# A change to a kernel

A Trainium2 kernel in raw Bass for eight cores. Each change is traced through the code before it is run; then its result is given, and at the end why.

## The inputs

From the reference program:

~~~python
kernel_name = 'mk_cond_resid_d1_seqx_r4_a0b8fd'
_drawn_inputs = setup_inputs
def setup_inputs(seed: int=0):
    np.random.seed(seed)
    _w = jnp.asarray
    def _rec_inputs():
        import jax
        import jax.numpy as jnp
        _rk = jax.random.key(seed)
        x = -0.000125 + 0.9999 * jax.random.normal(jax.random.fold_in(_rk, 1), (32, 256, 256), jnp.float32)
        _lenS = 256 - jax.random.randint(jax.random.fold_in(_rk, 7), (32,), 0, max(1, 256 // 4) + 1, jnp.int32)
        _lenS2 = 256 - jax.random.randint(jax.random.fold_in(_rk, 8), (32,), 0, max(1, 256 // 4) + 1, jnp.int32)
        cond_1024 = -0.00493535 + 1.00056 * jax.random.normal(jax.random.fold_in(_rk, 11), (32, 256), jnp.float32)
        return (x, cond_1024)
    x, cond_1024 = _rec_inputs()
    def _L0_cond_setup():
        import jax, jax.numpy as jnp
        import numpy as np
        import math
        N, T, D, H = (64, 128, 256, 256)
        key = jax.random.key(seed)
        k1, k2, k3, k4 = jax.random.split(key, 4)
        x = jax.random.normal(k1, (N, T, D), dtype=jnp.float32)
        h0 = jax.random.normal(k2, (N, H), dtype=jnp.float32)
        Wx = jax.random.normal(k3, (D, 4 * H), dtype=jnp.float32) / math.sqrt(D)
        Wh = jax.random.normal(k4, (H, 4 * H), dtype=jnp.float32) / math.sqrt(H)
        b = jnp.zeros((4 * H,), dtype=jnp.float32)
        return {'x': x, 'h0': h0, 'Wx': Wx, 'Wh': Wh, 'b': b}
    _L0_cond_all = _L0_cond_setup()
    _L0_cond_in = {k: v for k, v in _L0_cond_all.items() if k in ('Wx', 'Wh', 'b')}
    del _L0_cond_all
    return {'x': x, 'cond_1024': cond_1024, 'L0_cond_Wx': _L0_cond_in['Wx'], 'L0_cond_Wh': _L0_cond_in['Wh'], 'L0_cond_b': _L0_cond_in['b']}
def setup_inputs(seed=0):
    import zlib
    import numpy as np
    out = dict(_drawn_inputs(seed))
    spreads = {'L0_cond_b': (0.0, 0.1)}
    factors = {'cond_1024': 4.679}
    for name, (base, spread) in spreads.items():
        noise = np.random.default_rng([zlib.crc32(name.encode()), seed]).standard_normal(out[name].shape)
        drawn = base * np.exp(spread * noise) if base else spread * noise
        out[name] = jnp.asarray(drawn.astype(out[name].dtype))
    for name, factor in factors.items():
        out[name] = (out[name] * factor).astype(out[name].dtype)
    return out
~~~

## The kernel

This version passes the check below. Parts that the changes do not touch are left out, as marked.

~~~python
from contextlib import ExitStack, contextmanager
import concourse.bass as bass
from concourse import mybir
F32 = mybir.dt.float32
F16 = mybir.dt.float16
BF16 = mybir.dt.bfloat16
F32R = mybir.dt.float32r
I32 = mybir.dt.int32
ACT = mybir.ActivationFunctionType
ALU = mybir.AluOpType
AX_X = mybir.AxisListType.X
CORES = 8
P = 128
B, T, D, H = 32, 256, 256, 256
GATES = 4
ROWS = B // CORES
SEGMENTS = 16
SEG_LEN = T // SEGMENTS
COLS = SEGMENTS * ROWS
BLOCKS = H // P
REGIONS = GATES * BLOCKS
GATE_I, GATE_F, GATE_O, GATE_G = range(GATES)
ORDER = tuple((gate, m) for m in range(BLOCKS) for gate in (GATE_I, GATE_F, GATE_G)) + ((GATE_O, 0), (GATE_O, 1))
R_IFG = (range(0, 3), range(3, 6))
R_O = range(6, 8)
PARTS = 3
HALF = SEG_LEN // 2
BANKS = 8
GATE_BANKS = 3
TILE_BANKS = BANKS - GATE_BANKS
# ... lines 31 to 40 stand in the diff
H_SCALE = 2.0 ** 14
X_SCALE = 2.0 ** 7
W_TOP = 2.0 ** 14
W_LEAST = 2.0 ** -20
# ... lines 45 to 47 left out
DELTA_CHUNK = 4
DELTA_CHUNKS = SEG_LEN // DELTA_CHUNK
AHEAD = 3
PLAN = [(HALF + AHEAD, SEG_LEN), (0, 3 * SEG_LEN // 4), (0, 0), (0, 0)]
GENERAL = [(0, 0)] * SEGMENTS
COARSE_STEP, DIRECT_STEP, DELTA_STEP, GENERAL_STEP = range(4)
# ... lines 54 to 56 left out
        self.t, self.sweep, self.place = t, sweep, place
        self.kind = kind
# ... lines 59 to 66 left out
def steps_of(plan, t0, sweep0, general):
    flat = [(n, place) for n, (first, _) in enumerate(plan) for place in range(first, SEG_LEN)]
    steps = []
    for at, (n, place) in enumerate(flat):
        kind = GENERAL_STEP if general else COARSE_STEP if place < plan[n][1] else DELTA_STEP
        if kind == DELTA_STEP and any(before.coarse for before in steps[-DIRECT_STEPS:]):
            kind = DIRECT_STEP
        steps.append(Step(t0 + at, sweep0 + n, place, kind, place == plan[n][0] and sweep0 + n > 0, n == len(plan) - 1))
    for step, after in zip(steps, steps[1:]):
        step.fresh = after.kind in (COARSE_STEP, DIRECT_STEP)
    return steps
MAIN = steps_of(PLAN, 0, 0, False)
# ... lines 79 to 86 left out
HATS = [s for s in MAIN if not s.fresh and s.sweep < LAST_SWEEP]
for number, s in enumerate(HATS):
    s.hat_count = number + 1
for s in MAIN:
    s.hat_needed = max([u.hat_count for u in HATS if u.place == s.place and u.sweep < s.sweep], default=0)
FULL_FROM = {next(s.t for s in MAIN if not s.coarse): REGIONS,
             next(s.t for s in MAIN if not s.coarse and s.place < HALF): 2 * REGIONS}
WLO_PIECES = 8
W_PIECES = 2 * BLOCKS
CHUNK = 4
CHUNKS = SEG_LEN // CHUNK
TILES = [(half, r) for half in (1, 0) for r in range(REGIONS)]
# ... lines 99 to 113 stand in the diff
    return PRODUCTS[before:before + STEP_PRODUCTS[t]] if t < len(STEP_PRODUCTS) else []
def tiles_done(t):
    return [tile for tile, kind, k in (products_of(t - 1) if t > 0 else []) if (kind, k) == (KINDS[-1], BLOCKS - 1)]
# ... lines 117 to 123 stand in the diff
            return ctx.enter_context(nc.sbuf_tensor(name, shape, dt))
        def sem(name):
            return ctx.enter_context(nc.semaphore(name))
        wx_raw = sb("wx_raw", [P, BLOCKS, REGIONS, P])
        wx_hi = sb("wx_hi", [P, BLOCKS, REGIONS, P], F32R)
        wx_lo = sb("wx_lo", [P, BLOCKS, REGIONS, P], F32R)
        wh_raw = sb("wh_raw", [P, BLOCKS, REGIONS, P])
        wh_hi = sb("wh_hi", [P, BLOCKS, REGIONS, P], F16)
        wh_lo = sb("wh_lo", [P, BLOCKS, REGIONS, P], F16)
# ... lines 133 to 141 stand in the diff
        w_max = sb("w_max", [P, 1])
        row_pow2 = sb("row_pow2", [P, 1])
        top_pow2 = sb("top_pow2", [1, 1])
        w_pow2 = sb("w_pow2", [P, 1])
# ... lines 146 to 156 left out
        x_16 = sb("x_16", [P, BLOCKS, SEG_LEN, COLS], F16)
        x_hi = sb("x_hi", [P, BLOCKS, SEG_LEN, COLS], F32R)
        x_lo = sb("x_lo", [P, BLOCKS, SEG_LEN, COLS], F32R)
        xw_hi = sb("xw_hi", [P, SEG_LEN, REGIONS, COLS], F32R)
        xw_lo = sb("xw_lo", [P, SEG_LEN, REGIONS, COLS], F32R)
        y_sb = sb("y_sb", [P, SEG_LEN, BLOCKS, COLS])
        h_hi = sb("h_hi", [P, BLOCKS, ROWS + COLS], F16)
        h_lo = sb("h_lo", [P, BLOCKS, ROWS + COLS], F16)
        h_hat = sb("h_hat", [P, SEG_LEN, BLOCKS, ROWS + COLS], F16)
# ... lines 166 to 176 stand in the diff
        sig_o = sb("sig_o", [P, BLOCKS, COLS])
        tanh_c = sb("tanh_c", [P, BLOCKS, COLS])
        c_before = sb("c_before", [P, BLOCKS, COLS])
        apart = sb("apart", [P, 2, BLOCKS, COLS - ROWS])
# ... lines 181 to 186 left out
        table = sb("table", [1, 1])
        psum = ctx.enter_context(nc.psum_tensor("psum", [P, BANKS, BANK], F32))
        s_wx = [sem(f"wx{k}_loaded") for k in range(BLOCKS)]
# ... lines 190 to 197 stand in the diff
        s_zero = sem("states_zeroed")
        s_wmax = sem("w_max_ready")
        s_row = sem("row_powers_in_one_row")
# ... lines 201 to 204 left out
        s_wh16 = {e: sem(f"wh_16_by_{e}") for e in ("dve", "act")}
        s_x16 = [sem(f"x_16_{chunk}_ready") for chunk in range(CHUNKS)]
# ... lines 207 to 209 left out
        s_wxhi = {e: sem(f"wx_hi_by_{e}") for e in ("dve", "act")}
        s_wxlo = sem("wx_lo_ready")
# ... lines 212 to 221 left out
        s_tanh_g = [sem(f"tanh_g{m}_ready") for m in range(BLOCKS)]
        s_sig_if = [sem(f"sig_if{m}_ready") for m in range(BLOCKS)]
        s_sig_o = sem("sig_o_ready")
        s_tanh_c = [sem(f"tanh_c{m}_ready") for m in range(BLOCKS)]
        s_prod = [sem(f"prod{m}_ready") for m in range(BLOCKS)]
        s_c = [sem(f"c{m}_ready") for m in range(BLOCKS)]
        s_hi = [sem(f"h_or_delta{m}_ready") for m in range(BLOCKS)]
# ... lines 229 to 235 stand in the diff
        s_delta_max = sem("largest_delta_ready")
        s_check = sem("comparison_steps")
        s_count = sem("agreeing_partitions_counted")
# ... lines 239 to 241 left out
        def own(tile, m):
            return tile[:, m, ROWS:ROWS + COLS]
        def agrees_of(part):
            size = BLOCKS * (COLS - ROWS)
            return agrees[:, part * size:(part + 1) * size].rearrange("p (m c) -> p m c", m=BLOCKS)
        def gate_psum(s, bank):
            return psum[:, s.bank_set * GATE_BANKS + bank, 0:3 * COLS]
        def tile_psum(tile):
            return psum[:, tile_bank(tile)].rearrange("p (l c) -> p l c", c=COLS)
        def first_psum(r):
            return psum[:, GATE_BANKS + r // 2, r % 2 * (AHEAD + 1) * COLS:(r % 2 + 1) * (AHEAD + 1) * COLS]
        def first_gates_read(engine):
            for m in range(BLOCKS):
                engine.wait_ge(s_sig_if[m], 1)
                engine.wait_ge(s_tanh_g[m], 1)
# ... lines 257 to 263 left out
        def of_chunk(tile, chunk):
            return tile[:, :, chunk_places(chunk)]
        def x_of_chunk(chunk):
            return x_sb[:, chunk_places(chunk)].rearrange("p l k c -> p k l c")
        def gate_blocks(part):
            return slice(part * REGIONS // 2, (part + 1) * REGIONS // 2)
# ... lines 270 to 285 left out
        def _(sp):
            def store_all(y_before, stores_before):
                start = 0
                for end in STORE_ENDS:
                    sp.wait_ge(s_y, y_before + end)
                    sp.dma_start(out[:, start:end], y_sb[:, start:end]).then_inc(s_stored, 16)
                    start = end
                sp.wait_ge(s_stored, 16 * (stores_before + N_STORES))
            with general_path(sp, "sp"):
                store_all(SEG_LEN, N_STORES)
# ... lines 296 to 313 stand in the diff
        @block.gpsimd
        def _(pool):
            def run(steps):
                for s in steps:
                    h_of = h_f32[s.sweep % 2][:, s.place]
                    if s.last:
                        pool.wait_ge(s_h[0], s.h_count)
                        pool.wait_ge(s_h[1], s.h_count)
                        nc.gpsimd.tensor_tensor(y_sb[:, s.place], h_of, x_sb[:, s.place], ALU.add).then_inc(s_y, 1)
            with general_path(pool, "pool"):
                pool.wait_ge(s_stored, 16 * N_STORES)
                run(REST)
            nc.gpsimd.memset(h_hi[:].bitcast(I32), 0).then_inc(s_zero, 1)
            nc.gpsimd.memset(h_lo[:].bitcast(I32), 0).then_inc(s_zero, 1)
# ... lines 328 to 342 stand in the diff
            nc.gpsimd.tensor_scalar(h0_scaled[:, :], h0_sb[:, :], w_unscale[:, 0:1], None, ALU.mult).then_inc(s_h0, 1)
            pool.wait_ge(s_h0, 1)
            nc.gpsimd.tensor_copy(h0_parts[:, 0], h0_scaled[:, :]).then_inc(s_h0, 1)
            pool.wait_ge(s_h0, 2)
            nc.gpsimd.tensor_tensor(h0_rest[:, :], h0_scaled[:, :], h0_parts[:, 0], ALU.subtract).then_inc(s_h0, 1)
# ... lines 348 to 350 left out
            nc.gpsimd.tensor_tensor(h0_parts[:, 2], h0_rest[:, :], h0_parts[:, 1], ALU.subtract).then_inc(s_h0, 1)
            last_opens = next(s.t for s in MAIN if s.sweep == LAST_SWEEP)
            run(MAIN[:last_opens])
            for m in range(BLOCKS):
                pool.wait_ge(s_c[m], last_opens)
                nc.gpsimd.tensor_copy(c_before[:, m], own(c, m)).then_inc(s_before, 1)
            run(MAIN[last_opens:])
            leave_if_agreed(pool, "pool")
            pool.nop()
        @block.scalar
        def _(act):
            act.wait_ge(s_ones, 1)
# ... lines 363 to 369 stand in the diff
                act.wait_ge(s_tile, tile + 1)
                nc.scalar.activation(xw_hi[:, places(half), r], tile_psum(tile),
                                     ACT.Identity, bias=bias_sb[:, r:r + 1]).then_inc(s_xwhi, 1)
            def scale_x16(chunk):
                act.wait_ge(s_x[chunk], 16)
                nc.scalar.activation(of_chunk(x_16, chunk), x_of_chunk(chunk), ACT.Copy, scale=X_SCALE).then_inc(s_x16[chunk], 1)
            def cut_x(chunk):
                act.wait_ge(s_x[chunk], 16)
                nc.scalar.activation(of_chunk(x_hi, chunk), x_of_chunk(chunk), ACT.Copy).then_inc(s_xhi[chunk // 2], 1)
            def scale_wx16(k):
                act.wait_ge(s_wx[k], 16)
                nc.scalar.activation(wx_16[:, k, gate_blocks(1)], wx_raw[:, k, gate_blocks(1)], ACT.Copy,
                                     scale=X_SCALE).then_inc(s_wx16["act"], 1)
            def round_wh(k, part):
                act.wait_ge(s_wh[k][part], 16)
                nc.scalar.activation(wh_16[:, k, gate_blocks(part)], wh_raw[:, k, gate_blocks(part)], ACT.Copy).then_inc(s_wh16["act"], 1)
            def cut_wh(k, part):
                act.wait_ge(s_wh[k][part], 16)
                act.wait_ge(s_scale, 3)
                nc.scalar.activation(wh_hi[:, k, gate_blocks(part)], wh_raw[:, k, gate_blocks(part)], ACT.Copy,
                                     scale=w_scale[:, 0:1]).then_inc(s_whi, 1)
            unscale = act.alloc_register("unscale")
            def renew(s):
                for m in range(BLOCKS):
                    act.wait_ge(s_h[m], s.h_count)
                nc.scalar.activation(h_hat[:, s.place, :, ROWS:ROWS + COLS], h_f32[s.sweep % 2][:, s.place], ACT.Copy,
                                     scale=H_SCALE).then_inc(s_hat, 1)
            def run(steps):
                for s in steps:
                    t = s.t
                    scale = 1.0 / H_SCALE if s.coarse else unscale
                    for m in range(BLOCKS):
                        act.wait_ge(s_ifg[m], t)
                        nc.scalar.activation(sig_if[:, m].rearrange("p f c -> p (f c)"), gate_psum(s, m)[:, 0:2 * COLS],
                                             ACT.Sigmoid, scale=scale).then_inc(s_sig_if[m], 1)
                        nc.scalar.activation(tanh_g[:, m], gate_psum(s, m)[:, 2 * COLS:3 * COLS], ACT.Tanh,
                                             scale=scale).then_inc(s_tanh_g[m], 1)
                    act.wait_ge(s_o, t)
                    nc.scalar.activation(sig_o[:].rearrange("p m c -> p (m c)"), gate_psum(s, BLOCKS)[:, 0:2 * COLS],
                                         ACT.Sigmoid, scale=scale).then_inc(s_sig_o, 1)
                    for m in range(BLOCKS):
                        act.wait_ge(s_c[m], t + 1)
                        nc.scalar.activation(tanh_c[:, m], own(c, m), ACT.Tanh).then_inc(s_tanh_c[m], 1)
                    if t > 1 and t <= len(MAIN) and MAIN[t - 1].hat_count:
                        renew(MAIN[t - 1])
                    if t == 2:
                        scale_x16(0)
                    if t == 3:
                        cut_x(0)
                    if t == 4:
                        cut_x(1)
                    if t == 5:
# ... lines 422 to 458 stand in the diff
            act.nop()
        @block.tensor
        def _(pe):
            def keep_warm(count):
                for _ in range(count):
                    nc.tensor.matmul(psum[:, O_BANK, WARM_COLS], ones[:, 0:P], ones[:, WARM_COLS], start=True, stop=True, skip_group_check=True)
            def top_half(tile):
                return tile[:].bitcast(BF16).rearrange("p (n h) -> p h n", h=2)[:, 1]
            def product(to, weights, r, inputs, half, k, start=False):
                return nc.tensor.matmul(to, weights[:, k, r], inputs[:, k, places(half)], start=start, stop=False, skip_group_check=True)
# ... lines 469 to 473 left out
            def first_product(r, k):
                pe.wait_ge(s_x16[X16_CHUNKS[0]], 1)
# ... lines 476 to 481 left out
            def initial(tile, parts_and_weights):
                pe.wait_ge(s_h0, 2 + PARTS)
                for k in range(BLOCKS):
                    for parts, w in parts_and_weights:
                        for part in range(parts):
                            done = nc.tensor.matmul(tile_psum(tile)[:, 0, 0:ROWS], w[:, k, TILES[tile][1]],
                                                    h0_parts[:, part, k * ROWS:(k + 1) * ROWS], start=False, stop=False,
                                                    skip_group_check=True)
                return done
            def project(tile, kind, k):
                half, r = TILES[tile]
                if k == 0:
                    pe.wait_ge(s_wxhi["dve"], 1)
                    pe.wait_ge(s_wxhi["act"], 1)
                else:
                    pe.wait_ge(s_wxhi["dve"], 2)
                pe.wait_ge(s_xhi[half], 2)
                if kind == "hi":
                    if k == 0:
                        take_bank(tile)
                    done = product(tile_psum(tile), wx_hi, r, x_hi, half, k, start=(k == 0))
                elif kind == "lo":
# ... lines 504 to 510 stand in the diff
                        pe.wait_ge(s_whi, W_PIECES)
                        pe.wait_ge(s_wlo, WLO_PIECES)
                        done = initial(tile, ((PARTS, wh_hi), (PARTS - 1, wh_lo)))
                    done.then_inc(s_tile, 1)
            IFG0, IFG1, O = range(GATE_BANKS)
            def inject_coarse(s):
                if s.t == 1:
                    pe.wait_ge(s_bias_16, 2)
                    pe.wait_ge(s_wx16["dve"], BLOCKS)
                    pe.wait_ge(s_wx16["act"], BLOCKS)
                if s.t == 1 or s.place % CHUNK == 0:
                    pe.wait_ge(s_x16[s.place // CHUNK], 1)
                for bank in (IFG1, O, IFG0) if s.t - 1 in (ROW_STEP, TOP_STEP) else (IFG0, IFG1, O):
                    regions = (*R_IFG, R_O)[bank]
                    if s.t > 1:
                        pe.wait_ge(s_sig_o if regions is R_O else s_tanh_g[bank], s.t)
                    if s.t - 1 == ROW_STEP and bank == SCALE_BANK:
# ... lines 528 to 536 stand in the diff
                            pe.wait_ge(s_h0_coarse, 1)
                            for k in range(BLOCKS):
                                nc.tensor.matmul(to[:, 0:ROWS], wh_16[:, k, r], h0_coarse[:, k * ROWS:(k + 1) * ROWS], start=False, stop=False,
                                                 skip_group_check=True)
            def inject(s):
                if s.coarse:
                    inject_coarse(s)
                    return
                parts = ((eye_scaled, xw_hi), (eye_scaled, xw_lo))
                if s.t in FULL_FROM:
                    pe.wait_ge(s_eye, 1)
                    full_copied(pe, FULL_FROM[s.t])
                if s.kind == DELTA_STEP and MAIN[s.t - 1].hat_needed:
                    pe.wait_ge(s_hat, MAIN[s.t - 1].hat_needed)
                last_user = s.t - 2 if ALL_FULL + 2 <= s.t < len(MAIN) else s.t - 1
                for bank, regions in enumerate((*R_IFG, R_O)):
                    if s.t != ALL_FULL + 1:
                        pe.wait_ge(s_sig_o if regions is R_O else s_tanh_g[bank], last_user + 1)
                    for n, (eye_part, part) in enumerate(parts):
                        nc.tensor.matmul(gate_psum(s, bank)[:, 0:len(regions) * COLS], eye_part[:, :],
                                         part[:, s.place, regions[0]:regions[-1] + 1].rearrange("p r c -> p (r c)"),
                                         start=(n == 0), stop=False, skip_group_check=True)
                    if s.kind == DELTA_STEP:
                        for k in range(BLOCKS):
                            for weights in (wh_hi, wh_lo):
                                gates(s, bank, k, weights, h_hat[:, (s.place - 1) % SEG_LEN])
            def gates(s, bank, k, weights, state):
                first = 0 if s.opens else ROWS
                for at, r in enumerate((*R_IFG, R_O)[bank]):
                    done = nc.tensor.matmul(gate_psum(s, bank)[:, at * COLS:(at + 1) * COLS], weights[:, k, r], state[:, k, first:first + COLS],
                                            start=False, stop=False, skip_group_check=True)
                return done
            def recur(s, bank, k):
                if s.kind == DELTA_STEP:
                    return gates(s, bank, k, wh_hi, delta[:, (s.place - 1) % SEG_LEN])
                if s.coarse:
                    return gates(s, bank, k, wh_16, h_hat[:, (s.place - 1) % SEG_LEN])
                gates(s, bank, k, wh_hi, h_hat[:, (s.place - 1) % SEG_LEN])
                return gates(s, bank, k, wh_lo, h_hat[:, (s.place - 1) % SEG_LEN])
            def run(steps):
# ... lines 577 to 594 stand in the diff
                    if t == ROW_STEP:
                        row_of_powers(t)
                    if t == TOP_STEP:
                        largest_in_all_rows(t)
                    for tile, kind, k in products_of(t):
                        project(tile, kind, k)
                    if s is not MAIN[-1]:
                        inject(MAIN[t + 1])
            def high(s, bank, k):
                gates(s, bank, k, wh_hi, h_hi)
                return gates(s, bank, k, wh_lo, h_hi)
            def low(s, bank, k):
                return gates(s, bank, k, wh_hi, h_lo)
            def run_general(steps):
                for at, s in enumerate(steps):
# ... lines 610 to 616 left out
                    pe.wait_ge(s_lo[0], t - MAIN[-1].t)
                    low(s, IFG0, 0)
                    pe.wait_ge(s_lo[1], t - MAIN[-1].t)
# ... lines 620 to 622 left out
                    for k in range(BLOCKS):
                        high(s, O, k)
                        done = low(s, O, k)
                    done.then_inc(s_o, 1)
                    if at + 1 < len(steps):
                        inject(steps[at + 1])
            def row_of_powers(t):
                pe.wait_ge(s_tanh_g[0], t + 1)
                pe.wait_ge(s_eye_in, 16)
                pe.wait_ge(s_wmax, W_PIECES + 3)
                nc.tensor.matmul(psum[0:1, SCALE_BANK, ROW_COLS], top_half(row_pow2)[:, 0:1], top_half(eye_sb)[:, 0:P], start=True, stop=True,
                                 skip_group_check=True).then_inc(s_row, 1)
            def largest_in_all_rows(t):
                pe.wait_ge(s_tanh_g[0], t + 1)
                pe.wait_ge(s_row_max, 1)
                nc.tensor.matmul(psum[:, SCALE_BANK, TOP_COLS], ones[0:1, 0:P], top_half(top_pow2)[:, 0:1], start=True, stop=True,
                                 skip_group_check=True).then_inc(s_all_max, 1)
            pe.wait_ge(s_ones, 1)
            keep_warm(WARM_ENTRY)
            with general_path(pe, "pe"):
                inject(REST[0])
                run_general(REST)
            keep_warm(WARM_UP)
            for k in range(BLOCKS):
                for r in range(REGIONS):
# ... lines 648 to 658 stand in the diff
            pe.wait_ge(s_check, 8)
            nc.tensor.matmul(psum[0:1, 0, 0:2], all_agree[:, :], ones[:, 0:2], start=True, stop=True,
                             skip_group_check=True).then_inc(s_count, 1)
            leave_if_agreed(pe, "pe")
            pe.nop()
        @block.vector
# ... lines 665 to 670 stand in the diff
                                        ALU.subtract).then_inc(s_xlo[half], 1)
            def rest_wh(piece):
                k, part = divmod(piece, WLO_PIECES // BLOCKS)
                regions = slice(part * BLOCKS, (part + 1) * BLOCKS)
                dve.wait_ge(s_whi, 2 * k + part // 2 + 1)
                nc.vector.scalar_tensor_tensor(wh_lo[:, k, regions], wh_raw[:, k, regions], w_scale[:, 0:1], wh_hi[:, k, regions],
                                               ALU.mult, ALU.subtract).then_inc(s_wlo, 1)
            def rest_tile(tile):
                half, r = TILES[tile]
                dve.wait_ge(s_xwhi, tile + 1)
                nc.vector.scalar_tensor_tensor(xw_lo[:, places(half), r], tile_psum(tile), bias_sb[:, r:r + 1],
                                               xw_hi[:, places(half), r].bitcast(F32), ALU.add, ALU.subtract).then_inc(s_xwlo, 1)
            def largest(k, part):
                dve.wait_ge(s_wh[k][part], 16)
                at = 2 * k + part
                nc.vector.tensor_reduce(w_max_of[:, at:at + 1], wh_raw[:, k, gate_blocks(part)].rearrange("p r n -> p (r n)"),
                                        AX_X, ALU.max, apply_absolute_value=True).then_inc(s_wmax, 1)
# ... lines 688 to 700 left out
            def weight_scale():
                dve.wait_ge(s_scale, 2)
                nc.vector.tensor_scalar(w_scale[:, :], w_inv[:, :], W_TOP, None, ALU.mult).then_inc(s_scale, 1)
            def other_scales():
                dve.wait_ge(s_scale, 3)
                nc.vector.tensor_scalar(full_scale[:, :], w_inv[:, :], W_TOP * H_SCALE, None, ALU.mult).then_inc(s_scale, 1)
                nc.vector.tensor_scalar(w_unscale[:, :], w_pow2[:, :], 1.0 / W_TOP, None, ALU.mult).then_inc(s_scale, 1)
                nc.vector.tensor_scalar(un_scale[:, :], w_pow2[:, :], 1.0 / (W_TOP * H_SCALE), None, ALU.mult).then_inc(s_scale, 1)
            def cut_x(chunk):
                dve.wait_ge(s_x[chunk], 16)
                nc.vector.tensor_copy(of_chunk(x_hi, chunk), x_of_chunk(chunk)).then_inc(s_xhi[chunk // 2], 1)
            def scale_wx16(k):
                dve.wait_ge(s_wx[k], 16)
                nc.vector.tensor_scalar(wx_16[:, k, gate_blocks(0)], wx_raw[:, k, gate_blocks(0)], X_SCALE, None,
                                        ALU.mult).then_inc(s_wx16["dve"], 1)
# ... lines 716 to 728 left out
            def largest_delta(s):
                chunk = s.place // DELTA_CHUNK
# ... lines 731 to 743 left out
            def run(steps):
                for s in steps:
# ... lines 746 to 748 left out
                    def forget(m):
                        dve.wait_ge(s_sig_if[m], t + 1)
                        dve.wait_ge(s_c[m], t)
                        nc.vector.tensor_tensor(prod[:, m, F], sig_if[:, m, F], c[:, m, state], ALU.mult).then_inc(s_prod[m], 1)
                    def enter(m):
                        dve.wait_ge(s_tanh_g[m], t + 1)
                        nc.vector.tensor_tensor(prod[:, m, I], sig_if[:, m, I], tanh_g[:, m], ALU.mult).then_inc(s_prod[m], 1)
                    def next_c(m):
# ... lines 757 to 759 left out
                        nc.vector.tensor_tensor(own(c, m), prod[:, m, I], prod[:, m, F], ALU.add).then_inc(s_c[m], 1)
# ... lines 761 to 785 left out
                        full_h(s, 1)
                        delta_h(s, 0)
                        delta_h(s, 1)
# ... lines 789 to 812 stand in the diff
                for m in range(BLOCKS):
# ... lines 814 to 852 stand in the diff
                dve.wait_ge(s_c[m], end.t + 1)
            nc.vector.tensor_tensor(apart[:, 0], c[:, :, ROWS:COLS], c_before[:, :, kept], ALU.subtract).then_inc(s_check, 1)
            dve.wait_ge(s_check, 1)
# ... lines 856 to 859 left out
            nc.vector.scalar_tensor_tensor(agrees_of(0), apart[:, 0], -TOLERANCE, below[:, 0], ALU.is_ge, ALU.mult).then_inc(s_check, 1)
# ... lines 861 to 864 left out
            nc.vector.tensor_tensor(apart[:, 1], h_f32[end.sweep % 2][:, end.place, :, kept],
                                    h_f32[1 - end.sweep % 2][:, end.place, :, kept], ALU.subtract).then_inc(s_check, 1)
# ... lines 867 to 869 left out
            nc.vector.scalar_tensor_tensor(agrees_of(1), apart[:, 1], -TOLERANCE, below[:, 1], ALU.is_ge, ALU.mult).then_inc(s_check, 1)
# ... lines 871 to 873 left out
            nc.vector.tensor_copy(verdict[:, :], psum[0:1, 0, 0:1]).then_inc(s_verdict, 1)
            leave_if_agreed(dve, "dve")
            dve.nop()
# ... lines 877 to 883 stand in the diff
    from concourse.bass_utils import run_bass_kernel_spmd
    g, m = (list(v) for v in zip(*ORDER))
    def weights(w):
        w = np.asarray(w).reshape(BLOCKS, P, GATES, BLOCKS, P)[:, :, g, m]
        return np.ascontiguousarray(w.transpose(1, 0, 2, 3))
    x = np.asarray(x)
# ... lines 890 to 896 stand in the diff
        rows = slice(core * ROWS, (core + 1) * ROWS)
# ... lines 898 to 904 stand in the diff
    y = np.empty(x.shape, dtype=np.float32)
    for core in range(CORES):
        yc = res.results[core]["y"].reshape(P, SEG_LEN, BLOCKS, SEGMENTS, ROWS)
        y[core * ROWS:(core + 1) * ROWS] = yc.transpose(4, 3, 1, 2, 0).reshape(ROWS, T, D)
    return y
~~~

## The check

Each version is built for the chip and then run in the instruction-level simulator with its race detector on. The run must end, and the outputs must be finite and agree with the reference within bounds. A version can fail by a data race, a semaphore race, a deadlock, NaN or inf, wrong values, a read of memory that it has not written, or a refusal by the build. The simulator fills memory that was never written with NaN and refuses most reads of bytes that still belong to an earlier tile.

## Change 1, to the kernel above

~~~diff
--- before.py
+++ after.py
@@ -31,10 +31,10 @@
 BANK = 512
 O_BANK = 2
 SCALE_BANK = 0
-ROW_STEP, TOP_STEP = 4, 5
+ROW_STEP, TOP_STEP = 5, 6
 WARM_ENTRY = 8
-WARM_UP = 6
-BRIDGE = (4, 6, 2)
+WARM_UP = 8
+BRIDGE = 6
 WARM_COLS = slice(2 * P, BANK)
 ROW_COLS = slice(2 * P, 3 * P)
 TOP_COLS = slice(3 * P, 3 * P + 1)
@@ -99,15 +99,15 @@
 FIRST_TILES = range(TILE_BANKS)
 def tile_bank(tile):
     return GATE_BANKS + (tile + TILE_BANKS - 1) % TILE_BANKS
-KINDS = ("hi", "cross", "lo")
+KINDS = ("hi", "lo", "cross")
 def products(tile, kind):
     return [(tile, kind, k) for k in range(BLOCKS)]
-AHEAD_PRODUCTS = [p for tile in FIRST_TILES for p in products(tile, "hi")]
-PRODUCTS = (products(0, "cross") + products(1, "cross") + products(2, "cross")
-            + products(0, "lo") + products(3, "cross") + products(1, "lo") + products(4, "cross")
-            + products(2, "lo") + products(3, "lo") + products(4, "lo")
-            + [p for tile in range(TILE_BANKS, len(TILES)) for kind in KINDS for p in products(tile, kind)])
-STEP_PRODUCTS = [0, 5, 5, 5, 3] + [5] * 13 + [3]
+AHEAD_PRODUCTS = [p for tile in range(3) for p in products(tile, "hi")]
+PRODUCTS = [p for tile, kind in ((3, "hi"), (4, "hi"), (0, "lo"), (1, "lo"), (0, "cross"), (2, "lo"), (1, "cross"), (2, "cross"),
+                                 (3, "lo"), (3, "cross"), (4, "lo"), (5, "hi"), (5, "lo"), (4, "cross"), (5, "cross"))
+            for p in products(tile, kind)]
+PRODUCTS += [p for tile in range(TILE_BANKS + 1, len(TILES)) for kind in KINDS for p in products(tile, kind)]
+STEP_PRODUCTS = [0, 4, 4, 5, 5, 4, 4] + [5] * 12 + [4]
 assert sum(STEP_PRODUCTS) == len(PRODUCTS)
 def products_of(t):
     before = sum(STEP_PRODUCTS[:t])
@@ -117,7 +117,7 @@
 SWEEP_1 = next(s.t for s in MAIN if s.opens)
 X16_CHUNKS = [2, 3, 0, 1]
 STORE_ENDS = (4, 8, 12, 14, 15, 16)
-def lstm_residual(nc, x, h0, Wx, Wh, bias, bias_in_row, eye, out):
+def lstm_residual(nc, x, h0, Wx, Wh, bias, eye, out):
     ctx = ExitStack()
     with ctx:
         def sb(name, shape, dt=F32):
@@ -133,9 +133,8 @@
         wx_16 = sb("wx_16", [P, BLOCKS, REGIONS, P], F16)
         wh_16 = sb("wh_16", [P, BLOCKS, REGIONS, P], F16)
         bias_sb = sb("bias_sb", [P, REGIONS])
-        bias_row_sb = sb("bias_row_sb", [1, REGIONS * P])
-        bias_16 = sb("bias_16", [1, REGIONS * P], F16)
-        x_scales = sb("x_scales", [1, COLS], F16)
+        bias_16 = sb("bias_16", [P, REGIONS, COLS], F16)
+        eye_16 = sb("eye_16", [P, P], F16)
         eye_sb = sb("eye_sb", [P, P])
         eye_scaled = sb("eye_scaled", [P, P], F32R)
         w_max_of = sb("w_max_of", [P, W_PIECES + 1])
@@ -166,11 +165,11 @@
         delta = sb("delta", [P, SEG_LEN, BLOCKS, ROWS + COLS], F16)
         c = sb("c", [P, BLOCKS, ROWS + COLS])
         h_f32 = [sb(f"h_f32_{s}", [P, SEG_LEN, BLOCKS, COLS]) for s in range(2)]
-        first_if = sb("first_if", [P, BLOCKS, 2, AHEAD + 1, COLS])
-        first_g = sb("first_g", [P, BLOCKS, AHEAD + 1, COLS])
-        first_prod = sb("first_prod", [P, BLOCKS, AHEAD + 1, COLS])
-        first_kept = sb("first_kept", [P, BLOCKS, COLS])
-        first_c = sb("first_c", [P, BLOCKS, COLS])
+        first_i = sb("first_i", [P, BLOCKS, COLS, AHEAD + 1])
+        first_f = sb("first_f", [P, BLOCKS, COLS, AHEAD + 1])
+        first_g = sb("first_g", [P, BLOCKS, COLS, AHEAD + 1])
+        first_prod = sb("first_prod", [P, BLOCKS, COLS, AHEAD + 1])
+        first_c = sb("first_c", [P, BLOCKS, COLS, AHEAD + 1])
         sig_if = sb("sig_if", [P, BLOCKS, 2, COLS])
         prod = sb("prod", [P, BLOCKS, 2, COLS])
         tanh_g = sb("tanh_g", [P, BLOCKS, COLS])
@@ -190,8 +189,7 @@
         s_wh = [[sem(f"wh{k}{part}_loaded") for part in range(2)] for k in range(BLOCKS)]
         s_x = [sem(f"x{chunk}_loaded") for chunk in range(CHUNKS)]
         s_bias = sem("bias_loaded")
-        s_bias_row = sem("bias_row_loaded")
-        s_bias_16 = sem("bias_and_scales_16_ready")
+        s_bias_16 = sem("bias_16_and_eye_16_ready")
         s_small = sem("h0_loaded")
         s_eye_in = sem("eye_loaded")
         s_ones = sem("ones_ready")
@@ -229,7 +227,7 @@
         s_hat = sem("h_hat_renewed")
         s_h = [sem(f"h_f32_{m}_ready") for m in range(BLOCKS)]
         s_lo = [sem(f"h_lo{m}_ready") for m in range(BLOCKS)]
-        s_first = sem("steps_of_first_places")
+        s_first = [sem(f"steps_of_first_places{m}") for m in range(BLOCKS)]
         s_before = sem("c_before_ready")
         s_y = sem("y_ready")
         s_stored = sem("y_stored")
@@ -296,18 +294,17 @@
             def load_x(chunk):
                 sp.dma_start(x_sb[:, chunk_places(chunk)], x[:, chunk_places(chunk)]).then_inc(s_x[chunk], 16)
             load_x(2)
+            sp.dma_start(bias_sb[:, :], bias).then_inc(s_bias, 16)
             for k in range(BLOCKS):
                 sp.dma_start(wx_raw[:, k], Wx[:, k]).then_inc(s_wx[k], 16)
-            sp.dma_start(bias_row_sb[:, :], bias_in_row).then_inc(s_bias_row, 16)
+            sp.dma_start(eye_sb[:, :], eye).then_inc(s_eye_in, 16)
             load_x(3)
-            sp.dma_start(bias_sb[:, :], bias).then_inc(s_bias, 16)
             sp.dma_start(h0_sb[:, :], h0).then_inc(s_small, 16)
             for k in range(BLOCKS):
                 for part in range(2):
                     sp.dma_start(wh_raw[:, k, gate_blocks(part)], Wh[:, k, gate_blocks(part)]).then_inc(s_wh[k][part], 16)
             load_x(0)
             load_x(1)
-            sp.dma_start(eye_sb[:, :], eye).then_inc(s_eye_in, 16)
             store_all(0, 0)
             leave_if_agreed(sp, "sp")
             sp.nop()
@@ -328,15 +325,7 @@
             nc.gpsimd.memset(c[:], 0.0).then_inc(s_zero, 1)
             nc.gpsimd.memset(h_hat[:].bitcast(I32), 0).then_inc(s_zero, 1)
             nc.gpsimd.memset(delta[:].bitcast(I32), 0).then_inc(s_zero, 1)
-            nc.gpsimd.memset(x_scales[:, :], X_SCALE).then_inc(s_bias_16, 1)
-            def rest_wx(k):
-                pool.wait_ge(s_wxhi["dve"], k + 1)
-                pool.wait_ge(s_wxhi["act"], 1)
-                nc.gpsimd.tensor_tensor(wx_lo[:, k], wx_raw[:, k], wx_hi[:, k].bitcast(F32), ALU.subtract).then_inc(s_wxlo, 1)
-            rest_wx(0)
-            pool.wait_ge(s_bias_row, 16)
-            nc.gpsimd.tensor_scalar(bias_16[:, :], bias_row_sb[:, :], X_SCALE, None, ALU.mult).then_inc(s_bias_16, 1)
-            rest_wx(1)
+            nc.gpsimd.memset(first_f[:], 0.0).then_inc(s_zero, 1)
             pool.wait_ge(s_small, 16)
             nc.gpsimd.tensor_scalar(h0_coarse[:, :], h0_sb[:, :], H_SCALE, None, ALU.mult).then_inc(s_h0_coarse, 1)
             pool.wait_ge(s_scale, 5)
@@ -363,7 +352,7 @@
             nc.scalar.activation(table[:, :], ones[0:1, 0:1], ACT.Sigmoid)
             def first_gate(out, r, function, first=0):
                 act.wait_ge(s_first_tile, r // 2 * 2 + 2)
-                return nc.scalar.activation(out, first_psum(r)[:, first * COLS:].rearrange("p (l c) -> p l c", c=COLS), function,
+                return nc.scalar.activation(out, first_psum(r)[:, first * COLS:].rearrange("p (l c) -> p c l", c=COLS), function,
                                             bias=bias_sb[:, r:r + 1], scale=1.0 / H_SCALE)
             def cut_tile(tile):
                 half, r = TILES[tile]
@@ -422,37 +411,40 @@
                         scale_x16(1)
                     for tile in tiles_done(t):
                         cut_tile(tile)
-                    if t == 6:
+                    if t == 8:
                         cut_wh(0, 0)
                         cut_wh(0, 1)
-                    if t == 7:
+                    if t == 9:
                         cut_wh(1, 0)
                         cut_wh(1, 1)
-                    if t == 8:
+                    if t == 10:
                         act.wait_ge(s_scale, 6)
                         act.reg_load(unscale, un_scale[0:1, 0:1].bitcast(I32))
-                    if t == 9:
+                    if t == 11:
                         act.wait_ge(s_eye_in, 16)
                         nc.scalar.activation(eye_scaled[:, :], eye_sb[:, :], ACT.Copy, scale=full_scale[:, 0:1]).then_inc(s_eye, 1)
             with general_path(act, "act"):
                 run(REST)
-            scale_x16(2)
+            act.wait_ge(s_bias, 16)
+            nc.scalar.activation(bias_16[:, :, :], bias_sb[:, :].unsqueeze(2).to_broadcast([P, REGIONS, COLS]), ACT.Copy,
+                                 scale=X_SCALE).then_inc(s_bias_16, 1)
             scale_wx16(0)
             nc.scalar.activation(wx_hi[:, 0, gate_blocks(1)], wx_raw[:, 0, gate_blocks(1)], ACT.Copy).then_inc(s_wxhi["act"], 1)
             scale_wx16(1)
-            act.wait_ge(s_bias, 16)
+            act.wait_ge(s_eye_in, 16)
+            nc.scalar.activation(eye_16[:, :], eye_sb[:, :], ACT.Copy, scale=X_SCALE).then_inc(s_bias_16, 1)
+            act.wait_ge(s_zero, 6)
             for m in range(BLOCKS):
-                first_gate(first_if[:, m, 0], R_IFG[m][0], ACT.Sigmoid)
-                first_gate(first_if[:, m, 1, 1:], R_IFG[m][1], ACT.Sigmoid, first=1).then_inc(s_sig_if[m], 1)
+                first_gate(first_i[:, m], R_IFG[m][0], ACT.Sigmoid)
+                first_gate(first_f[:, m, :, 1:], R_IFG[m][1], ACT.Sigmoid, first=1).then_inc(s_sig_if[m], 1)
                 first_gate(first_g[:, m], R_IFG[m][2], ACT.Tanh).then_inc(s_tanh_g[m], 1)
             for m in range(BLOCKS):
-                done = first_gate(sig_o[:, m:m + 1], R_O[m], ACT.Sigmoid, first=AHEAD)
+                done = first_gate(sig_o[:, m].unsqueeze(2), R_O[m], ACT.Sigmoid, first=AHEAD)
             done.then_inc(s_sig_o, 1)
-            round_wh(0, 1)
+            round_wh(1, 0)
             for m in range(BLOCKS):
-                act.wait_ge(s_c[m], 1)
-                nc.scalar.activation(tanh_c[:, m], own(c, m), ACT.Tanh).then_inc(s_tanh_c[m], 1)
-            round_wh(1, 0)
+                act.wait_ge(s_first[m], 2)
+                nc.scalar.activation(tanh_c[:, m], first_c[:, m, :, AHEAD], ACT.Tanh).then_inc(s_tanh_c[m], 1)
             round_wh(1, 1)
             run(MAIN[1:])
             leave_if_agreed(act, "act")
@@ -504,7 +496,7 @@
                     pe.wait_ge(s_xlo[half], k + 1)
                     done = product(tile_psum(tile), wx_hi, r, x_lo, half, k)
                 else:
-                    pe.wait_ge(s_wxlo, k + 1)
+                    pe.wait_ge(s_wxlo, r // (REGIONS // 2) * BLOCKS + k + 1)
                     done = product(tile_psum(tile), wx_lo, r, x_hi, half, k)
                 if (kind, k) == (KINDS[-1], BLOCKS - 1):
                     if half == 0:
@@ -528,9 +520,11 @@
                         pe.wait_ge(s_row_max, 1)
                     if s.t - 1 == TOP_STEP and bank == SCALE_BANK:
                         pe.wait_ge(s_scale, 2)
+                    nc.tensor.matmul(gate_psum(s, bank)[:, 0:len(regions) * COLS], eye_16[:, :],
+                                     bias_16[:, regions[0]:regions[-1] + 1].rearrange("p r c -> p (r c)"),
+                                     start=True, stop=False, skip_group_check=True)
                     for at, r in enumerate(regions):
                         to = gate_psum(s, bank)[:, at * COLS:(at + 1) * COLS]
-                        nc.tensor.matmul(to, bias_16[0:1, r * P:(r + 1) * P], x_scales[0:1, :], start=(at == 0), stop=False, skip_group_check=True)
                         for k in range(BLOCKS):
                             nc.tensor.matmul(to, wx_16[:, k, r], x_16[:, k, s.place], start=False, stop=False, skip_group_check=True)
                         if s.opens:
@@ -577,18 +571,19 @@
                 for s in steps:
                     t = s.t
                     if t == 1:
-                        pe.wait_ge(s_zero, 5)
+                        pe.wait_ge(s_zero, 6)
                         pe.wait_ge(s_wh16["dve"], 1)
-                        pe.wait_ge(s_wh16["act"], 1)
                     pe.wait_ge(s_hi[0], t)
                     recur(s, IFG0, 0)
                     if t == 1:
-                        pe.wait_ge(s_wh16["act"], 2)
+                        pe.wait_ge(s_wh16["act"], 1)
                     pe.wait_ge(s_hi[1], t)
                     recur(s, IFG0, 1).then_inc(s_ifg[0], 1)
+                    if t == 1:
+                        pe.wait_ge(s_wh16["dve"], 2)
                     recur(s, IFG1, 0)
                     if t == 1:
-                        pe.wait_ge(s_wh16["act"], 3)
+                        pe.wait_ge(s_wh16["act"], 2)
                     recur(s, IFG1, 1).then_inc(s_ifg[1], 1)
                     recur(s, O, 0)
                     recur(s, O, 1).then_inc(s_o, 1)
@@ -648,11 +643,10 @@
                     done = first_product(r, k)
                     if k == BLOCKS - 1:
                         done.then_inc(s_first_tile, 1)
-            keep_warm(BRIDGE[0])
+            inject(MAIN[1])
             project(*AHEAD_PRODUCTS[0])
             project(*AHEAD_PRODUCTS[1])
-            keep_warm(BRIDGE[1])
-            inject(MAIN[1])
+            keep_warm(BRIDGE)
             for product_ahead in AHEAD_PRODUCTS[2:]:
                 project(*product_ahead)
             run(MAIN[1:])
@@ -665,6 +659,12 @@
         def _(dve):
             nc.vector.memset(ones[:, :], 1.0).then_inc(s_ones, 1)
             nc.vector.memset(w_max_of[:, W_PIECES:], W_LEAST).then_inc(s_wmax, 1)
+            def rest_wx(k, part):
+                dve.wait_ge(s_wxhi["dve"], k + 1)
+                if k == 0:
+                    dve.wait_ge(s_wxhi["act"], 1)
+                nc.vector.tensor_tensor(wx_lo[:, k, gate_blocks(part)], wx_raw[:, k, gate_blocks(part)],
+                                        wx_hi[:, k, gate_blocks(part)].bitcast(F32), ALU.subtract).then_inc(s_wxlo, 1)
             def rest_x(half, k):
                 dve.wait_ge(s_xhi[half], 2)
                 nc.vector.tensor_tensor(x_lo[:, k, places(half)], x_sb[:, places(half), k], x_hi[:, k, places(half)].bitcast(F32),
@@ -789,24 +789,32 @@
                     if s.last and (s.place % DELTA_CHUNK == DELTA_CHUNK - 1 or s.place == SEG_LEN - 2):
                         largest_delta(s)
                     if t == 1:
+                        rest_x(1, 0)
                         rest_x(1, 1)
+                    if t == 2:
+                        rest_wx(0, 0)
+                        rest_wx(1, 0)
+                    if t == 3:
+                        largest(0, 0)
                         largest(0, 1)
-                    if t == 2:
+                    if t == 4:
                         largest(1, 0)
                         largest(1, 1)
-                    if t == 3:
                         row_powers()
                     for tile in tiles_done(t - 1):
                         rest_tile(tile)
                     if t == 5:
+                        rest_wx(0, 1)
+                    if t == 6:
+                        rest_wx(1, 1)
                         weight_scale()
-                    if t == 6:
+                    if t == 7:
                         other_scales()
                     if t in (7, 8):
                         rest_x(0, t - 7)
-                    if 7 <= t < 11:
-                        rest_wh(2 * (t - 7))
-                        rest_wh(2 * (t - 7) + 1)
+                    if 9 <= t < 11:
+                        for piece in range(4):
+                            rest_wh(4 * (t - 9) + piece)
             end = MAIN[-1]
             with general_path(dve, "dve"):
                 dve.wait_ge(s_y, SEG_LEN)
@@ -814,39 +822,36 @@
                     high_h(end, m)
                     low_h(end, m)
                 run(REST)
-            def first_entering(m):
+            def first_cells(m):
+                dve.wait_ge(s_tanh_g[m], 1)
                 dve.wait_ge(s_sig_if[m], 1)
-                dve.wait_ge(s_tanh_g[m], 1)
-                nc.vector.tensor_tensor(first_prod[:, m], first_if[:, m, 0], first_g[:, m], ALU.mult).then_inc(s_first, 1)
-            def first_place(place):
-                before = first_prod[:, :, 0] if place == 1 else first_c[:, :]
-                dve.wait_ge(s_first, 2 * place)
-                nc.vector.tensor_tensor(first_kept[:, :], first_if[:, :, 1, place], before, ALU.mult).then_inc(s_first, 1)
-                dve.wait_ge(s_first, 2 * place + 1)
-                if place < AHEAD:
-                    nc.vector.tensor_tensor(first_c[:, :], first_kept[:, :], first_prod[:, :, place], ALU.add).then_inc(s_first, 1)
-                else:
-                    for m in range(BLOCKS):
-                        nc.vector.tensor_tensor(own(c, m), first_kept[:, m], first_prod[:, m, place], ALU.add).then_inc(s_c[m], 1)
+                nc.vector.tensor_tensor(first_prod[:, m], first_i[:, m], first_g[:, m], ALU.mult).then_inc(s_first[m], 1)
+                dve.wait_ge(s_first[m], 1)
+                nc.vector.tensor_tensor_scan(first_c[:, m].rearrange("p c l -> p (c l)"), first_f[:, m].rearrange("p c l -> p (c l)"),
+                                             first_prod[:, m].rearrange("p c l -> p (c l)"), 0.0, ALU.mult, ALU.add).then_inc(s_first[m], 1)
+            def round_wh(k, part):
+                dve.wait_ge(s_wh[k][part], 16)
+                nc.vector.tensor_copy(wh_16[:, k, gate_blocks(part)], wh_raw[:, k, gate_blocks(part)]).then_inc(s_wh16["dve"], 1)
+            def scale_x16(chunk):
+                dve.wait_ge(s_x[chunk], 16)
+                nc.vector.tensor_scalar(of_chunk(x_16, chunk), x_of_chunk(chunk), X_SCALE, None, ALU.mult).then_inc(s_x16[chunk], 1)
+            scale_x16(2)
             cut_x(2)
             scale_wx16(0)
             nc.vector.tensor_copy(wx_hi[:, 0, gate_blocks(0)], wx_raw[:, 0, gate_blocks(0)]).then_inc(s_wxhi["dve"], 1)
             scale_wx16(1)
             nc.vector.tensor_copy(wx_hi[:, 1], wx_raw[:, 1]).then_inc(s_wxhi["dve"], 1)
-            dve.wait_ge(s_x[3], 16)
-            nc.vector.tensor_scalar(of_chunk(x_16, 3), x_of_chunk(3), X_SCALE, None, ALU.mult).then_inc(s_x16[3], 1)
+            scale_x16(3)
             cut_x(3)
-            dve.wait_ge(s_wh[0][0], 16)
-            nc.vector.tensor_copy(wh_16[:, 0, gate_blocks(0)], wh_raw[:, 0, gate_blocks(0)]).then_inc(s_wh16["dve"], 1)
-            largest(0, 0)
-            dve.wait_ge(s_zero, 5)
-            first_entering(0)
-            first_entering(1)
-            for place in range(1, AHEAD + 1):
-                first_place(place)
+            round_wh(0, 0)
+            first_cells(0)
+            round_wh(0, 1)
+            first_cells(1)
+            for m in range(BLOCKS):
+                dve.wait_ge(s_first[m], 2)
+                nc.vector.tensor_copy(own(c, m), first_c[:, m, :, AHEAD]).then_inc(s_c[m], 1)
             fresh_h(MAIN[0], 0)
             fresh_h(MAIN[0], 1)
-            rest_x(1, 0)
             run(MAIN[1:])
             kept = slice(0, COLS - ROWS)
             for m in range(BLOCKS):
@@ -877,7 +882,7 @@
 def core_program(nc, shapes):
     names = {n: nc.dram_tensor(n, shape, F32, kind="ExternalInput").ap() for n, shape in shapes.items()}
     y = nc.dram_tensor("y", [P, SEG_LEN, BLOCKS, COLS], F32, kind="ExternalOutput").ap()
-    lstm_residual(nc, names["x"], names["h0"], names["Wx"], names["Wh"], names["bias"], names["bias_row"], names["eye"], y)
+    lstm_residual(nc, names["x"], names["h0"], names["Wx"], names["Wh"], names["bias"], names["eye"], y)
 def kernel(x, cond_1024, L0_cond_Wx, L0_cond_Wh, L0_cond_b):
     import numpy as np
     import concourse.bacc as bacc
@@ -890,7 +895,6 @@
     h0 = np.asarray(cond_1024)
     wx, wh = weights(L0_cond_Wx), weights(L0_cond_Wh)
     bias = np.ascontiguousarray(np.asarray(L0_cond_b).reshape(GATES, BLOCKS, P)[g, m].T)
-    bias_row = np.ascontiguousarray(bias.T).reshape(1, REGIONS * P)
     eye = np.eye(P, dtype=np.float32)
     in_maps = []
     for core in range(CORES):
@@ -898,7 +902,7 @@
         xc = x[rows].reshape(ROWS, SEGMENTS, SEG_LEN, BLOCKS, P).transpose(4, 2, 3, 1, 0).reshape(P, SEG_LEN, BLOCKS, COLS)
         hc = h0[rows].reshape(ROWS, BLOCKS, P).transpose(2, 1, 0).reshape(P, BLOCKS * ROWS)
         in_maps.append({"x": np.ascontiguousarray(xc), "h0": np.ascontiguousarray(hc),
-                        "Wx": wx, "Wh": wh, "bias": bias, "bias_row": bias_row, "eye": eye})
+                        "Wx": wx, "Wh": wh, "bias": bias, "eye": eye})
     nc = bacc.Bacc("TRN2", target_bir_lowering=False, num_devices=1)
     core_program(nc, {name: a.shape for name, a in in_maps[0].items()})
     res = run_bass_kernel_spmd(nc, in_maps, core_ids=list(range(CORES)))
~~~

### Trace

1. The diff, in order.
 - Constants: `ROW_STEP, TOP_STEP` become 5, 6; `WARM_UP` 8; `BRIDGE` 6.
 - Products: `KINDS` ends in "cross"; 3 tiles ahead; new `PRODUCTS` and `STEP_PRODUCTS`.
 - Bias: `bias_16` becomes [P, 8, 64] fp16, `eye_16` is new, and the bias row input and its DMA go.
 - First cells: `first_i`, `first_f`, `first_g`, `first_prod`, `first_c` are [P, 2, 64, 4]; `s_first` is a pair.
 - SP: DMA order. Pool: a memset of `first_f`, `s_zero` 6; `rest_wx` leaves it.
 - ACT: `cut_wh` at t = 8, 9, the unscale load at 10, `eye_scaled` at 11; new prologue.
 - PE: `s_wxlo` counts, one bias matmul per bank, `s_wh16` waits, `inject(MAIN[1])` ahead of `keep_warm(BRIDGE)`.
 - DVE: `rest_wx`, `largest`, scales and `rest_wh` move; a scan replaces the place loop.
 - Host: `bias_row` is gone.

2. Product counts. Ahead: 3 tiles x 2 = 6. The explicit list has 15 entries x 2 = 30. Tiles 6..15 give 10 x 6 = 60. `PRODUCTS` has 90 and, with 6, makes 96 = 16 x 6. `STEP_PRODUCTS` sums to 0+4+4+5+5+4+4 = 26, +60, +4 = 90, so the assert holds. Its entries number 7 + 12 + 1 = 20, indices 0..19. The earlier list had 5 + 13 + 1 = 19, indices 0..18. The final products therefore move from step 18 to step 19.

3. Early trips. Step 1: tiles 3 and 4 hi. Step 2: 0 and 1 lo. Step 3: 0 cross, 2 lo, 1 cross k=0. Step 4: 1 cross k=1, 2 cross, 3 lo. Step 5: 3 cross, 4 lo. Step 6: 5 hi, 5 lo. Step 7: 4 cross, 5 cross, 6 hi k=0. The "cross" k=1 order is 0, 1, 2, 3, 4, 5, so `s_tile` still counts tiles in order. Tile 5 shares bank 7 with tile 0; tile 0 is finished in step 3, cut by ACT at t=4 and rested by DVE at t=5, ahead of PE step 6. The wait inside `take_bank` is not printed.

4. `s_wxlo`: does the new count match its order? DVE issues (0,0), (1,0) at t=2, (0,1) at 5 and (1,1) at 6, so the values are 1, 2, 3, 4. PE waits `r // 4 * 2 + k + 1`. Tile 0 cross in step 3 needs 1 and 2; tile 4 (r=4) in step 7 needs 3 and 4, given at DVE t=6. That matches.

5. The middle: half-0 tile 8 occupies product indices 42..47. The cumulative counts are 46 after step 10 and 51 after step 11, so its cross k=1 is in step 11. It needs `s_whi` 4 (ACT t=8, 9) and `s_wlo` 8 (DVE t=9, 10, four pieces each). Both come earlier. `rest_x(0, ...)` at t=7, 8 serves its lo products in step 10.

6. The end against the consumer. `PLAN[0] = (11, 16)` gives t=0..4. Sweep 1 has t=5+place, 5..20, coarse below place 12, so the first non-coarse step is t=17. Sweep 2 place 0 is t=21, not coarse and below `HALF`. Hence `FULL_FROM` is {17: 8, 21: 16}.
 At t=17: tile 7 (indices 36..41) ends in step 10, is cut at ACT t=11 and rested at DVE t=12. This is safe.
 At t=21: tile 15 has indices 84..89. Cumulative counts are 86 after step 18 and 90 after step 19, so it ends in step 19.

7. Who produces the sixteenth copy? `tiles_done(t)` looks at `products_of(t - 1)`. ACT calls `cut_tile(15)` at t=20. DVE uses `for tile in tiles_done(t - 1)`, so `rest_tile(15)` is in its t=21 trip, behind that trip's `forget`, `enter` and h work. PE, at the end of step 20, runs `inject(MAIN[21])`, which calls `full_copied(pe, 16)`. The body of `full_copied` is left out. Its data need is printed, though: the inject reads `xw_lo[:, place 0, 0:8]`, including r=7, which is exactly tile 15's `xw_lo`.

8. Can DVE t=21 proceed while PE sits there? `forget` does `dve.wait_ge(s_sig_if[m], t + 1)`, which is 22. ACT gives one increment per step, the 22nd in step 21, after `act.wait_ge(s_ifg[m], 21)`. PE gives `s_ifg` 21 through `recur(s, IFG0, 1)` of step 21, which stands behind the blocked inject in the PE stream. The cycle is PE inject(21) -> `s_xwlo` 16 -> DVE t=21 -> `s_sig_if` 22 -> ACT step 21 -> `s_ifg` 21 -> PE. In the passing code tile 15 ended in step 18, so DVE rested it at t=20, whose gates PE had already issued. The extra entry of `STEP_PRODUCTS` removes that single step of slack. Nothing in the printed general path breaks the cycle.

9. `keep_warm(BRIDGE)` after `inject(MAIN[1])`: does it disturb the O bank? It writes `psum[:, O_BANK, 256:512]` with `start=True`, and the injection holds columns 0:128 of bank 2. The Trainium skill's PSUM page says a first matmul clears the written bits of the whole 2 KiB bank over its quadrants. `recur(s, O, 0)` with `start=False` then overwrites the injected x and bias part. Step 1's output gate is wrong (coarse sweep 0, place 12). This is a second, separate fault, finite, whose effect later sweeps may shrink.

10. `wh_16` in step 1. IFG0 (regions 0..2) needs (0,0), which is dve 1, and (1,0), which is act 1. IFG1 (3..5) also needs (0,1), dve 2, and (1,1), act 2. All are waited for before use.

11. The scan: `first_f` at l=0 stays 0 from the Pool memset, and `first_gate(first_f[:, m, :, 1:])` fills the rest after `s_zero` 6. The flattened c-major order therefore restarts each column. DVE waits on both gates and on `s_first[m]` 1, and the copy to `own(c, m)` waits for 2. The inputs all start at partition 0.

12. Bias: both `bias_16` and `eye_16` are ACT-written with `s_bias_16` 2, waited for at t=1. eye/16 scaling gives X_SCALE squared, 2^14 = `H_SCALE`, matching the x products. Space: -6272 bytes of the old bias buffers, +1280, and +1024 for the first cells, so less than before.

13. `s_wmax`: 1 memset, 4 `largest` and 2 from `row_powers` by DVE t=4, needed as 7 in `ROW_STEP` 5. `weight_scale` at t=6 follows `TOP_STEP` 6. The row-max placement is in unprinted lines.

14. Weighing. The cleared O bank alters values early but stops nothing. The cycle of steps 7 and 8 lies on fixed program order, so every schedule reaches it before any store completes the run. The remaining reservation is the unseen body of `full_copied`; a weaker wait there would let PE read tile 15's `xw_lo` before it is written instead. The forecast is a deadlock, with PE waiting in the injection of step 21 for tile 15.

Verdict before the run: it deadlocks (chance of passing: 4 in 100).

### Result

The version deadlocked.

~~~text
DeadlockException: Deadlock detected!
simulate(): machine quiescent with 19 timeline(s) still parked — deadlock:
  core 0 I-169: parked on SemWait { wait: SyncWait { sync_type: semaphore, id: 157, ant_name: Some("c0_ready"), wait_mode: sem_ge_imm, wait_value: Some(37), wait_reg: None }, receive_overhead_ns: 35 }
  core 0 I-21152: parked on SemWait { wait: SyncWait { sync_type: semaphore, id: 144, ant_name: Some("xw_lo_ready"), wait_mode: sem_ge_imm, wait_value: Some(16), wait_reg: None }, receive_overhead_ns: 12 }
  core 0 I-30711: parked on SemWait { wait: SyncWait { sync_type: semaphore, id: 150, ant_name: Some("sig_if0_ready"), wait_mode: sem_ge_imm, wait_value: Some(22), wait_reg: None }, receive_overhead_ns: 11 }
  core 0 I-3633: parked on SemWait { wait: SyncWait { sync_type: semaphore, id: 145, ant_name: Some("ifg0_in_psum"), wait_mode: sem_ge_imm, wait_value: Some(21), wait_reg: None }, receive_overhead_ns: 8 }
[cut]
~~~

## Trying a fix

Steps 6 to 8 found it: I-21152 waits for `xw_lo_ready` 16, I-30711 for `sig_if0_ready` 22 and I-3633 for `ifg0_in_psum` 21, step 8's cycle; the message is cut. Tile 15 has to end in step 18. Step 9 found the second slip, `keep_warm(BRIDGE)` behind `inject(MAIN[1])`, mended too.

~~~diff
--- before.py
+++ after.py
@@ -108,5 +108,5 @@
             for p in products(tile, kind)]
 PRODUCTS += [p for tile in range(TILE_BANKS + 1, len(TILES)) for kind in KINDS for p in products(tile, kind)]
-STEP_PRODUCTS = [0, 4, 4, 5, 5, 4, 4] + [5] * 12 + [4]
+STEP_PRODUCTS = [0, 4, 4, 5, 5, 4, 4] + [5] * 8 + [6] * 4
 assert sum(STEP_PRODUCTS) == len(PRODUCTS)
 def products_of(t):
@@ -644,8 +644,8 @@
                     if k == BLOCKS - 1:
                         done.then_inc(s_first_tile, 1)
+            keep_warm(BRIDGE)
             inject(MAIN[1])
             project(*AHEAD_PRODUCTS[0])
             project(*AHEAD_PRODUCTS[1])
-            keep_warm(BRIDGE)
             for product_ahead in AHEAD_PRODUCTS[2:]:
                 project(*product_ahead)
~~~

The sum stays 26 + 40 + 24 = 90, over indices 0 to 18. Steps 15 to 18 end tiles 12 to 15, so `rest_tile(15)` runs at t=20, before the injection of step 21 is needed. Tile 15 reuses the bank of tile 10, which ends in step 13 and is rested at t=15. The warming matmuls no longer clear bits under a live injection. Left-out lines and faults after step 21 remain the risk. Chance of passing: 85 in 100.

The patched version passed the check.

The run confirms that tile 15 ending in step 18 removes the cycle; it was not made on a chip. The patch cures this, spreading the products over 19 entries as before the change. The `keep_warm` hunk was not tested alone, rests on the unprinted `bank_set` of step 1, and gives up warming between the first projections and the rest. By the code, resting `tiles_done(t)` on DVE would be another place; it was not run.

## Why change 1 failed

A producer may not stand behind a wait that needs work which its consumer issues only behind its own wait for that product. The rule comes from the code: each engine's waits stand in its own instruction stream, so a chip would hang too (not run). Before the change, the list of 19 entries let the last tile end one step earlier, and its rest ran beside gates that PE had already issued.

For the second place, the rule is the one step 9 takes from the Trainium skill's PSUM page: a warming matmul with `start=True` may not come between the matmuls of an accumulation that is open in the same bank and quadrants.

The trace in hindsight. Steps 7 and 8 decided it, resting on the counts of steps 2 and 6, and they hold.

The body of `full_copied` was left out; the message settles its wait. Step 13 rests on unprinted parts of `row_powers` and of the row-max placement.

Step 9's bank claim needs `s.bank_set` of step 1, which is not printed. If that is 0, the lost x and bias part likely spoils only a coarse step that later sweeps redo. The patched version moves the warming ahead; the first run stopped before its outputs could be compared.

To carry over. When work spread over pipeline steps is rescheduled, recompute the step in which the last item ends, add each consumer's lag (here one step for ACT, two for DVE), and check that the sum is no later than the step at whose end PE issues the injection that needs the item (here 20, for `MAIN[21]`: 18 + 2 passes, 19 + 2 does not). An assert on the total does not see the added step.
